# A change to a kernel

A Trainium2 kernel in raw Bass. Each change is traced through the code before it is run; then its result is given, and at the end why.

## The inputs

From the reference program:

~~~python
kernel_name = 'mk_macaron_d2_jaxref_r8_bc55f7'
~~~

The reference program's inputs, by name, type and shape:

~~~text
L0_attn_x: float32 [8, 512, 128]
L0_attn_Wq: float32 [1024, 128]
L0_attn_Wk: float32 [1024, 128]
L0_attn_Wv: float32 [1024, 128]
L0_attn_Wo: float32 [128, 1024]
L0_attn_bo: float32 [128]
L0_ffn_w_gate: float32 [352, 128]
L0_ffn_w_up: float32 [352, 128]
L0_ffn_w_down: float32 [128, 352]
L1_attn_w_qkv: float32 [6, 128, 384]
L1_attn_w_out: float32 [6, 128, 128]
L1_attn_b_out: float32 [6, 128]
L1_attn_gamma: float32 [6, 128]
L1_attn_beta: float32 [6, 128]
L1_ffn_Wg: float32 [8, 128]
L1_ffn_W1: float32 [8, 256, 128]
L1_ffn_W2: float32 [8, 256, 128]
L1_ffn_W3: float32 [8, 128, 256]
~~~

## The kernel

This version passes the check below. Parts that the changes do not touch are left out, as marked.

~~~python
from contextlib import ExitStack
import concourse.bass as bass
# ... lines 3 to 8 stand in the diff
ds = bass.ds
P = 128
NB = 8
TPB = 4
SEQ = TPB * P
NT = NB * TPB
HEADS, DH = 16, 64
PAIRS = HEADS // 2
UPP = 2 * TPB
INTER = 352
INTER_PAD = 384
BLK = 16
E = 8
EH = 256
# ... lines 23 to 28 stand in the diff
class Chain:
    def __init__(self, eng, sem, base=0):
        self.eng, self.sem, self.base, self.n = eng, sem, base, 0
    def link(self, ins):
        self.n += 1
        ins.then_inc(self.sem, 1)
        self.eng.wait_ge(self.sem, self.base + self.n)
# ... lines 36 to 40 left out
        last = v.bn_stats(w["stats"][:, t, :], src[:, t, :])
# ... lines 42 to 51 left out
    for _ in range(3):
# ... lines 53 to 55 left out
def ln_apply(nc, src, dst, w, first=0):
    for t in range(src.shape[1]):
        c = slice(first + t, first + t + 1)
        last = nc.vector.tensor_scalar(dst[:, t, :], src[:, t, :], w["mean"][:, c], w["rstd"][:, c], ALU.subtract, ALU.mult)
# ... lines 60 to 70 left out
    ch.link(nc.vector.tensor_reduce(amax, blk(src), AX.X, ALU.max, apply_absolute_value=True))
# ... lines 72 to 82 left out
def ln_scratch(sb, tag, n=TPB):
    return {"stats": sb(f"{tag}_stats", [P, n, 6]), **{x: sb(f"{tag}_{x}", [P, n]) for x in ("mean", "gap", "var", "rstd", "tmp")}}
class Scope:
    def __init__(self, nc, ctx, tag):
        self.nc, self.ctx, self.tag = nc, ctx, tag
    def sb(self, name, shape, dt=F32):
        return self.ctx.enter_context(self.nc.sbuf_tensor(f"{self.tag}_{name}", shape, dt))
    def bank(self, name, n=1):
        shape = [P, 512] if n == 1 else [P, n, 512]
        return self.ctx.enter_context(self.nc.psum_tensor(f"{self.tag}_{name}", shape, F32))
    def sem(self, name):
        return self.ctx.enter_context(self.nc.semaphore(f"{self.tag}_{name}"))
def load_stage(nc, mem, dram):
    with ExitStack() as ctx:
# ... lines 97 to 105 left out
        zeroed, loaded, chain, q_done, dq_done, turned = (
            s.sem(n) for n in ("zeroed", "loaded", "chain", "q_done", "dq_done", "turned"))
        REST = INTER - 2 * P
        with nc.Block() as block:
            @block.sync
            def _(sp):
                sp.wait_ge(zeroed, 2)
                for i, name in enumerate(("w_gate", "w_up")):
                    dst = wgu[:, i * INTER_PAD:(i + 1) * INTER_PAD].rearrange("p (j k) -> p j k", k=P)
                    sp.dma_start(dst[:, 0:2, :], dram[name][0:2 * P, :].rearrange("(j p) k -> p j k", p=P)).then_inc(loaded, 16)
                    sp.dma_start(dst[0:REST, 2, :], dram[name][2 * P:INTER, :]).then_inc(loaded, 16)
                sp.dma_start(wd[:], dram["w_down"]).then_inc(loaded, 16)
                x_tiles = dram["x"].rearrange("b (q p) d -> p (b q) d", p=P)
# ... lines 119 to 129 stand in the diff
                act.dma_start(mem["w12T"][:, :, EH:2 * EH], dram["w2T"]).then_inc(mem["moe_w_loaded"], 16)
                act.dma_start(mem["w3T"][:], dram["w3T"].rearrange("e (j p) d -> p e j d", p=P)).then_inc(mem["moe_w_loaded"], 16)
                act.dma_start(mem["wgT"][:], dram["wgT"]).then_inc(mem["moe_w_loaded"], 16)
                act.dma_start(mem["wqkv"][:], dram["w_qkv"].rearrange("l d n -> d l n")).then_inc(mem["l1_w_loaded"], 16)
                act.dma_start(mem["wv1T"][:], dram["wv1T"].rearrange("l c d -> c l d")).then_inc(mem["l1_w_loaded"], 16)
                act.dma_start(mem["wout"][:], dram["w_out"].rearrange("l c j -> c l j")).then_inc(mem["l1_w_loaded"], 16)
                act.dma_start(mem["gammaT"][:], dram["gammaT"]).then_inc(mem["l1_w_loaded"], 16)
                act.dma_start(mem["betaT"][:], dram["betaT"]).then_inc(mem["l1_w_loaded"], 16)
                act.dma_start(mem["boutb"][:], dram["b_out"].to_broadcast([P, DEPTH, P])).then_inc(mem["l1_w_loaded"], 16)
                act.wait_ge(turned, 3)
                nc.scalar.copy(mem["wguT"][:, 0:INTER], banks[0][:, 0:INTER])
                nc.scalar.copy(mem["wguT"][:, INTER:2 * INTER], banks[1][:, 0:INTER])
                nc.scalar.copy(mem["wdT"][:], banks[2][:, 0:INTER_PAD])
            @block.gpsimd
# ... lines 144 to 150 stand in the diff
                nc.gpsimd.memset(dq_d[:, INTER:INTER_PAD], 0.0)
                pool.wait_ge(q_done, 1)
                fp4_rescale(nc, q_gu[:], sc_gu[:], dq_gu[:])
                pool.wait_ge(q_done, 2)
                fp4_rescale(nc, q_d[:], sc_d[:], dq_d[:, 0:INTER]).then_inc(dq_done, 1)
            @block.vector
            def _(dve):
                for i in range(2):
                    last = nc.vector.memset(wgu[96:P, i * INTER_PAD + 2 * P:(i + 1) * INTER_PAD], 0.0).then_inc(zeroed, 1)
                for e in range(E):
                    nc.vector.memset(mem["rank"][:, e:e + 1], float(E - e))
                dve.wait_ge(loaded, 80)
                ch = Chain(dve, chain)
                fp4_grid(nc, ch, wgu[:], q_gu[:], sc_gu[:], w)
                nc.vector.sem_inc(q_done, 1)
                fp4_grid(nc, ch, wd[:], q_d[:], sc_d[:], w)
                nc.vector.sem_inc(q_done, 1)
                dve.wait_ge(mem["x_loaded"], 16 * NB)
            @block.tensor
            def _(pe):
                pe.wait_ge(dq_done, 2)
                for i, src in enumerate((dq_gu[:, 0:INTER_PAD], dq_gu[:, INTER_PAD:], dq_d[:])):
                    for j in range(3):
                        last = nc.tensor.transpose(banks[i][:, j * P:(j + 1) * P], src[:, j * P:(j + 1) * P], mem["ident"][:])
                    last.then_inc(turned, 1)
def ffn_stage(nc, mem, tag):
    UT = 2
    UPG = 4
    GT = UT * UPG
    UNITS = NT // UT
    with ExitStack() as ctx:
# ... lines 182 to 190 left out
        silu, h = (s.sb(n, [P, UT, INTER]) for n in ("silu", "h"))
# ... lines 192 to 204 left out
        with nc.Block() as block:
            @block.vector
            def _(dve):
                def x_part(g, ch):
# ... lines 209 to 213 left out
                def add(n):
                    dve.wait_ge(down_done, n + 1)
                    xt = mem["x"][:, ds(((n + UNITS - 1) & (UNITS - 1)) * UT, UT), :]
# ... lines 217 to 238 left out
            def _(pool):
                nc.gpsimd.memset(hq[0][:, :, INTER:INTER_PAD], 0.0).then_inc(padded, 1)
                nc.gpsimd.memset(hq[1][:], 0.0).then_inc(hq_done, 1)
                def x_part(g):
# ... lines 243 to 262 left out
            def _(act):
# ... lines 264 to 287 left out
            def _(pe):
# ... lines 289 to 294 left out
                def turn(g):
# ... lines 296 to 301 left out
                            last = nc.tensor.transpose(turn_x[:, t * P:(t + 1) * P], xq[:, c:c + P], mem["ident"][:])
# ... lines 303 to 322 left out
                with pe.Fori(0, NT // GT // 2) as gg:
                    for k in range(2):
                        g = gg * 2 + k
                        for v in range(UPG):
                            n = g * UPG + v
                            pe.wait_ge(h_done, n + 1)
                            if v == UPG - 1:
                                pe.wait_ge(xqT_ready, 2 * g + 4)
                            gate_up((v + 1) % UPG, k if v < UPG - 1 else 1 - k)
                            way_down(n, v)
# ... lines 333 to 347 stand in the diff
            v1, v2, k1, ex, p1, p2 = (s.sb(n, [P, NT]) for n in ("v1", "v2", "k1", "ex", "p1", "p2"))
            l_done, l_out, gap_done, ex_done = (s.sem(n) for n in ("l_done", "l_out", "gap_done", "ex_done"))
        with nc.Block() as block:
            @block.vector
            def _(dve):
                with dve.Fori(0, NB // 2) as g:
                    for k in range(2):
                        b = g * 2 + k
                        ch = Chain(dve, chain, b * LN_LINKS)
                        dve.wait_ge(t_done, b + 1)
                        layer_norm(nc, ch, mem["x"][:, ds(b * TPB, TPB), :], xn[k][:], lnw)
                        nc.vector.sem_inc(xn_done, 1)
# ... lines 360 to 363 left out
                rank = mem["rank"][:].unsqueeze(1).to_broadcast(wide)
                v = nc.vector
                dve.wait_ge(l_out, NB)
# ... lines 367 to 375 left out
                v.tensor_tensor(v2[:], v2[:], v1[:], ALU.subtract).then_inc(gap_done, 1)
# ... lines 377 to 379 left out
                ch.link(v.scalar_tensor_tensor(out=p2[:], in0=ex[:], scalar=0.5, in1=p1[:], op0=ALU.mult, op1=ALU.mult))
                ch.link(v.tensor_scalar(p1[:], p1[:], 0.5, None, ALU.mult))
                ch.link(v.tensor_tensor(is1[:], is1[:], bc(p1[:]), ALU.mult))
                ch.link(v.tensor_tensor(is2[:], is2[:], bc(p2[:]), ALU.mult))
# ... lines 384 to 396 stand in the diff
                                           logit_bank[k][:, 0:TPB * E].rearrange("p (t e) -> p t e", e=E)).then_inc(l_out, 1)
# ... lines 398 to 419 stand in the diff
                            last.then_inc(l_done, 1)
# ... lines 421 to 429 stand in the diff
        pT = [s.sb(f"pT{i}", [P, 2, TPB, SEQ]) for i in range(2)]
        oT = [s.sb(f"oT{i}", [P, SEQ]) for i in range(2)]
        nmax, esum, rinv = (s.sb(n, [P, 4]) for n in ("nmax", "esum", "rinv"))
        score = [s.bank(f"score{i}") for i in range(2)]
# ... lines 434 to 461 stand in the diff
                    dve.wait_ge(s_done, n + 1)
# ... lines 463 to 626 stand in the diff
        silu = [s.sb(f"silu{i}", [P, SEQ]) for i in range(2)]
        gT = [s.sb(f"gT{i}", [P, SEQ]) for i in range(4)]
        h1 = [s.bank(f"h1_{i}") for i in range(2)]
        h2 = [s.bank(f"h2_{i}") for i in range(2)]
        y = [s.bank(f"y{i}") for i in range(2)]
        hid_done, silu_done, g_done, y_done, added = (s.sem(n) for n in ("hid_done", "silu_done", "g_done", "y_done", "added"))
        HALVES = EH // P
        UNITS = E * HALVES
        with nc.Block() as block:
            @block.vector
# ... lines 637 to 643 stand in the diff
                    for u in range(UNITS):
                        e, j = divmod(u, HALVES)
                        gated(b * UNITS + u + 1, u + 1)
                        if j == HALVES - 1:
                            dve.wait_ge(y_done, b * E + e + 1)
                            dve.wait_ge(added, b * E + e + 2)
                            for t in range(TPB):
                                xt = mem["x"][:, ds(b * TPB + t, 1), :]
                                last = nc.vector.scalar_tensor_tensor(
                                    out=xt, in0=y[e % 2][:, t * P:(t + 1) * P].unsqueeze(1),
                                    scalar=mem["we"][:, ds(b * TPB + t, 1), e], in1=xt, op0=ALU.mult, op1=ALU.add)
                            last.then_inc(added, 1)
            @block.scalar
# ... lines 657 to 663 stand in the diff
                    for u in range(UNITS):
                        silu_half(b * UNITS + u + 2, u + 2)
            @block.tensor
# ... lines 667 to 676 stand in the diff
                    for u in range(UNITS):
                        e, j = divmod(u, HALVES)
                        pe.wait_ge(g_done, b * UNITS + u + 1)
                        hidden(b if u < UNITS - 2 else (b + 1) & (NB - 1), u + 2)
                        if j == 0:
                            pe.wait_ge(added, b * E + e + 1)
# ... lines 683 to 688 left out
def linear_attn_stage(nc, mem, tag):
    with ExitStack() as ctx:
# ... lines 691 to 704 left out
        (chain, xn_done, th_done, hT_done, q_done, k_done, qmax_done, kmax_done, eq_done, ek_done, inv_done, et_done,
         eqT_done, m_done, ms_done, g_done, gs_done, f_done, fs_done, o_done, y_done, biased) = (s_.sem(n) for n in (
# ... lines 707 to 713 left out
        with nc.Block() as block:
            @block.vector
            def _(dve):
                ch = Chain(dve, chain)
                for b in range(0, NB, 2):
                    pair = slice(b * TPB, (b + 2) * TPB)
# ... lines 720 to 733 left out
                for s in SLOTS:
# ... lines 735 to 750 left out
                    first = s + 2 + s % 2
# ... lines 752 to 759 left out
                for b in range(NB):
                    xb = mem["x"][:, batch(b), :]
                    nc.vector.tensor_tensor(xb, xb, ya[:, batch(b), :], ALU.add)
            @block.gpsimd
            def _(pool):
                pool.wait_ge(mem["l1_w_loaded"], 16 * 6)
                for s in range(STEPS):
                    pool.wait_ge(xn_done, s + 1)
                    yb = ya[:, batch(s), :]
                    nc.gpsimd.tensor_tensor(yb, yb, mem["boutb"][:, s // NB, :].unsqueeze(1).to_broadcast([P, TPB, P]), ALU.add)\
                      .then_inc(biased, 1)
            @block.scalar
            def _(act):
                act.wait_ge(mem["l1_w_loaded"], 16 * 6)
                for s in SLOTS:
# ... lines 775 to 777 left out
                    if live(s + 1):
                        l = (s + 1) // NB
                        act.wait_ge(th_done, s + 2)
                        nc.scalar.activation(hT[(s + 1) % 6][:], th[:], ACT.Identity, bias=mem["betaT"][:, l:l + 1],
                                             scale=mem["gammaT"][:, l:l + 1]).then_inc(hT_done, 1)
# ... lines 783 to 801 left out
            def _(pe):
# ... lines 803 to 820 left out
                            last = nc.tensor.transpose(th[:, tiles[t]], xn[(s + 1) % 4][:, t, :], mem["ident"][:])
# ... lines 822 to 836 left out
                            last = nc.tensor.transpose(etb[:, tiles[t]], eq[(s - 1) % 2][:, tiles[t]], mem["ident"][:])
# ... lines 838 to 851 left out
def store_stage(nc, mem, out):
    with ExitStack() as ctx:
        stored = Scope(nc, ctx, "st").sem("stored")
        out_tiles = out.rearrange("b (q p) d -> p (b q) d", p=P)
        with nc.Block() as block:
            @block.sync
# ... lines 858 to 888 stand in the diff
            run[name]()
STAGES = ("load", "ffn0", "norm0", "attn", "ffn1", "norm1", "moe0", "lin", "norm2", "moe1", "store")
def lay_out(inputs):
    import numpy as np
# ... lines 893 to 904 left out
def kernel(**inputs):
# ... lines 906 to 909 left out
    dram = {n: nc.dram_tensor(f"in_{n}", a.shape, mybir.dt.from_np(a.dtype), kind="ExternalInput").ap()
# ... lines 911 to 915 left out
~~~

## The check

Each version is built for the chip and then run in the instruction-level simulator with its race detector on. The run must end, and the outputs must be finite and agree with the reference within bounds. A version can fail by a data race, a semaphore race, a deadlock, NaN or inf, wrong values, a read of memory that it has not written, or a refusal by the build. The simulator fills memory that was never written with NaN and refuses most reads of bytes that still belong to an earlier tile. The race detector takes semaphore waits and drains, with what follows from them, as order. Queue order serves between TensorE's matmuls and transposes, except in the row-tile case below; on another engine it does not order a compute instruction's write after an earlier compute instruction's read, whatever the distance. It also counts as data races, when nothing orders them, two engines on one PSUM bank and 32-partition quadrant, reads included; two matmuls from different row tiles of one tiling mode into one bank and quadrant; and two Pool instructions in which different Q7 cores both read or both write the same 16 partitions, the cores being counted from each operand's start partition. A wait on an engine's compute instruction covers its earlier compute instructions. Most reads of SBUF or PSUM bytes last written under another tensor's name are refused, padding included.

## Change 1, to the kernel above

~~~diff
--- before.py
+++ after.py
@@ -3,6 +3,7 @@
 from concourse import mybir
 F32 = mybir.dt.float32
 I32 = mybir.dt.int32
+F16 = mybir.dt.float16
 ALU = mybir.AluOpType
 ACT = mybir.ActivationFunctionType
 AX = mybir.AxisListType
@@ -23,6 +24,8 @@
 DEPTH = 6
 LN_EPS = 1e-5
 SM_EPS = 1e-10
+W_ATTN = 64.0
+W_MOE = 256.0
 EXP_MASK = 0x7F800000
 RSQRT_SEED = float(0x5F3759DF)
 ROUND_TO_HALF = 1.5 * 2.0 ** 22
@@ -119,11 +122,10 @@
                 for b in range(NB):
                     sp.dma_start(mem["x"][:, b * TPB:(b + 1) * TPB, :], x_tiles[:, b * TPB:(b + 1) * TPB, :])\
                       .then_inc(mem["x_loaded"], 16)
-                for name in ("wqT", "wkT", "wvT"):
-                    sp.dma_start(mem[name][:], dram[name]).then_inc(mem["attn_w_loaded"], 16)
+                for i, name in enumerate(("wqT", "wkT", "wvT")):
+                    sp.dma_start(mem["w_attn"][:, i, :], dram[name]).then_inc(mem["attn_w_loaded"], 16)
                 sp.dma_start(mem["woT"][:], dram["woT"].rearrange("(g k) n -> k g n", k=P)).then_inc(mem["attn_w_loaded"], 16)
-                for t in range(TPB):
-                    sp.dma_start(mem["bo4"][:, t * P:(t + 1) * P], dram["bo"]).then_inc(mem["attn_w_loaded"], 16)
+                sp.dma_start(mem["bo"][:], dram["bo"].to_broadcast([P, P])).then_inc(mem["attn_w_loaded"], 16)
             @block.scalar
             def _(act):
                 act.dma_start(mem["w12T"][:, :, 0:EH], dram["w1T"]).then_inc(mem["moe_w_loaded"], 16)
@@ -144,7 +146,6 @@
             def _(pool):
                 ident = mem["ident"]
                 nc.gpsimd.memset(ident[:], 0.0).then_inc(dq_done, 1)
-                nc.gpsimd.memset(mem["ones"][:], 1.0)
                 pool.wait_ge(dq_done, 1)
                 nc.gpsimd.affine_select(out=ident[:], in_=ident[:], compare_op=ALU.not_equal, fill=1.0, base=0,
                                         pattern=[[-1, P]], channel_multiplier=1)
@@ -333,15 +334,16 @@
                             if v == 1:
                                 turn(g + 1)
                 way_down(UNITS, UPG)
-def norm_stage(nc, mem, tag, gating):
+def norm_stage(nc, mem, tag, gating, splits, w_loaded=None):
     with ExitStack() as ctx:
         s = Scope(nc, ctx, tag)
         lnw = ln_scratch(s.sb, "ln")
         xn = [s.sb(f"xn{i}", [P, TPB, P]) for i in range(2)]
         turned = [s.bank(f"turned{i}") for i in range(2)]
-        chain, xn_done, t_done, xT_done = (s.sem(n) for n in ("chain", "xn_done", "t_done", "xT_done"))
+        chain, xn_done, t_done, x_hi, x_lo, w_scaled, w_hi = (
+            s.sem(n) for n in ("chain", "xn_done", "t_done", "x_hi", "x_lo", "w_scaled", "w_hi"))
+        xTb = [s.sb(f"xTb{i}", [P, SEQ]) for i in range(2)]
         if gating:
-            xTb = [s.sb(f"xTb{i}", [P, SEQ]) for i in range(2)]
             logit_bank = [s.bank(f"logit{i}") for i in range(2)]
             wide = [P, NT, E]
             logits, rest, is1, is2, key = (s.sb(n, wide) for n in ("logits", "rest", "is1", "is2", "key"))
@@ -384,13 +386,20 @@
                 ch.link(v.tensor_tensor(mem["we"][:], is1[:], is2[:], ALU.add))
             @block.scalar
             def _(act):
+                if splits:
+                    act.wait_ge(*w_loaded)
+                for src, hi, lo, scale in splits:
+                    nc.scalar.mul(src, src, scale).then_inc(w_scaled, 1)
+                for i, (src, hi, lo, scale) in enumerate(splits):
+                    act.wait_ge(w_scaled, i + 1)
+                    nc.scalar.copy(hi, src).then_inc(w_hi, 1)
                 with act.Fori(0, NB // 2) as g:
                     for k in range(2):
                         b = g * 2 + k
                         act.wait_ge(t_done, b + 3)
-                        if gating:
-                            nc.scalar.copy(xTb[k][:], turned[k][:])
-                        nc.scalar.copy(mem["xT"][:, ds(b * SEQ, SEQ)], turned[k][:]).then_inc(xT_done, 1)
+                        act.wait_ge(x_lo, b + 1)
+                        nc.scalar.copy(xTb[k][:], turned[k][:])
+                        nc.scalar.copy(mem["xT"][:, 0, ds(b * SEQ, SEQ)], turned[k][:]).then_inc(x_hi, 1)
                         if gating:
                             act.wait_ge(l_done, b + 1)
                             nc.scalar.copy(logits[:, ds(b * TPB, TPB), :],
@@ -398,22 +407,35 @@
                 if gating:
                     act.wait_ge(gap_done, 1)
                     nc.scalar.activation(ex[:], v2[:], ACT.Exp).then_inc(ex_done, 1)
+            @block.gpsimd
+            def _(pool):
+                for i, (src, hi, lo, scale) in enumerate(splits):
+                    pool.wait_ge(w_hi, i + 1)
+                    nc.gpsimd.tensor_tensor(lo, src, hi, ALU.subtract)
+                nc.gpsimd.sem_inc(x_lo, 2)
+                with pool.Fori(0, NB // 2) as g:
+                    for k in range(2):
+                        b = g * 2 + k
+                        pool.wait_ge(x_hi, b + 3)
+                        cols = ds(b * SEQ, SEQ)
+                        nc.gpsimd.tensor_tensor(mem["xT"][:, 1, cols], xTb[k][:], mem["xT"][:, 0, cols], ALU.subtract)\
+                          .then_inc(x_lo, 1)
             @block.tensor
             def _(pe):
                 nc.tensor.sem_inc(t_done, 2)
-                nc.tensor.sem_inc(xT_done, 2)
+                nc.tensor.sem_inc(x_hi, 2)
                 if gating:
                     pe.wait_ge(mem["moe_w_loaded"], 64)
                 with pe.Fori(0, NB // 2) as g:
                     for k in range(2):
                         b = g * 2 + k
                         pe.wait_ge(xn_done, b + 1)
-                        pe.wait_ge(xT_done, b + 1)
+                        pe.wait_ge(x_hi, b + 1)
                         for t in range(TPB):
                             last = nc.tensor.transpose(turned[k][:, t * P:(t + 1) * P], xn[k][:, t, :], mem["ident"][:])
                         last.then_inc(t_done, 1)
                         if gating:
-                            pe.wait_ge(xT_done, b + 3)
+                            pe.wait_ge(x_hi, b + 3)
                             for t in range(TPB):
                                 last = nc.tensor.matmul(logit_bank[k][:, t * E:(t + 1) * E], xTb[k][:, t * P:(t + 1) * P],
                                                         mem["wgT"][:], start=True, stop=True)
@@ -421,9 +443,11 @@
 def attn_stage(nc, mem, tag):
     with ExitStack() as ctx:
         s = Scope(nc, ctx, tag)
-        xTb = s.sb("xTb", [P, SEQ])
-        qz = [s.sb(f"qz{i}", [P, 2, SEQ]) for i in range(2)]
-        kT = [s.sb(f"kT{i}", [P, SEQ]) for i in range(2)]
+        xb = s.sb("xb", [P, 2, SEQ], F16)
+        qs = [s.sb(f"qs{i}", [P, 2, SEQ], F16) for i in range(2)]
+        whole = [s.sb(f"whole_{n}", [P, SEQ]) for n in "qk"]
+        part = [s.sb(f"part_{n}", [P, 2, SEQ], F16) for n in "qk"]
+        kk = [s.sb(f"kk{i}", [P, 2, 2, SEQ], F16) for i in range(2)]
         vv = [s.sb(f"v{i}", [P, TPB, P]) for i in range(4)]
         ee = [s.sb(f"exp{i}", [P, SEQ]) for i in range(2)]
         pn = [s.sb(f"pn{i}", [P, SEQ]) for i in range(2)]
@@ -434,28 +458,58 @@
         turn = [s.bank(f"turn{i}") for i in range(2)]
         proj = [s.bank(f"proj{i}") for i in range(2)]
         pv, out = s.bank("pv"), s.bank("out")
-        (zeroed, xT_copied, s_done, max_done, exp_done, chain, rinv_done, pn_done, t_done, t_out, proj_done, proj_out,
-         pv_done, pv_out, out_done, out_free, pool_turn) = (s.sem(n) for n in (
-             "zeroed", "xT_copied", "s_done", "max_done", "exp_done", "chain", "rinv_done", "pn_done", "t_done", "t_out",
-             "proj_done", "proj_out", "pv_done", "pv_out", "out_done", "out_free", "pool_turn"))
+        (zeroed, x_copied, s_done, max_done, exp_done, chain, rinv_done, pn_done, t_done, t_out_act, t_out_dve, proj_done,
+         hi_done, lo_done, stacked, v_out, pv_done, pv_out, out_done, biased, x_added, pool_turn) = (s.sem(n) for n in (
+             "zeroed", "x_copied", "s_done", "max_done", "exp_done", "chain", "rinv_done", "pn_done", "t_done", "t_out_act",
+             "t_out_dve", "proj_done", "hi_done", "lo_done", "stacked", "v_out", "pv_done", "pv_out", "out_done", "biased",
+             "x_added", "pool_turn"))
         UPB = PAIRS * UPP
-        LOOK = 2
+        LOOK = 3
+        BY_ACT, BY_DVE = (0, 3, 6), (1, 2, 4, 5, 7)
+        halves = (slice(0, DH), slice(DH, P))
+        XY = [(0, 0), (0, 1), (1, 0)]
+        def turned_out(engine, copy, n, p, i):
+            engine.wait_ge(t_done, n + 1)
+            head, qt = divmod(i, TPB)
+            copy(pT[p % 2][:, head, :, qt * P:(qt + 1) * P], turn[i % 2][:].rearrange("p (t q) -> p t q", q=P))\
+                .then_inc(t_out_act if i in BY_ACT else t_out_dve, 1)
         with nc.Block() as block:
             @block.gpsimd
             def _(pool):
-                nc.gpsimd.memset(qz[0][:], 0.0).then_inc(zeroed, 1)
-                nc.gpsimd.memset(qz[1][:], 0.0).then_inc(zeroed, 1)
                 def normalise(n, i):
                     pool.wait_ge(rinv_done, n + 1)
-                    pool.wait_ge(t_done, n + 1)
-                    nc.gpsimd.sem_inc(pool_turn, 1)
+                    if not isinstance(n, int):
+                        pool.wait_ge(t_done, n - 1)
+                        nc.gpsimd.sem_inc(pool_turn, 1)
                     nc.gpsimd.tensor_scalar(pn[i % 2][:], ee[i % 2][:], rinv[:, i % 4:i % 4 + 1], 1.0, ALU.mult, ALU.mult)\
                       .then_inc(pn_done, 1)
-                nc.gpsimd.sem_inc(pn_done, 2)
+                def low(g, which):
+                    pool.wait_ge(hi_done, 2 * g + 1 + which)
+                    nc.gpsimd.sem_inc(pool_turn, 1)
+                    nc.gpsimd.tensor_tensor(part[which][:, 1, :], whole[which][:], part[which][:, 0, :], ALU.subtract).then_inc(lo_done, 1)
+                nc.gpsimd.memset(vv[3][:], 0.0).then_inc(zeroed, 1)
+                nc.gpsimd.sem_inc(biased, 1)
+                low(0, 0)
+                low(0, 1)
+                nc.gpsimd.memset(pT[1][:], 0.0).then_inc(zeroed, 1)
                 normalise(0, 0)
+                normalise(1, 1)
                 with pool.Fori(0, NB) as b:
-                    for u in range(UPB):
-                        normalise(b * UPB + u + 1, u + 1)
+                    for p in range(PAIRS):
+                        g = b * PAIRS + p
+                        for i in range(UPP):
+                            u = p * UPP + i
+                            normalise(b * UPB + u + 2, u + 2)
+                            if i == 0:
+                                low(g + 1, 0)
+                            if i == 1:
+                                low(g + 1, 1)
+                            if p == 3 and i == 6:
+                                pool.wait_ge(x_added, b + 1)
+                                nc.gpsimd.sem_inc(pool_turn, 1)
+                                xt = mem["x"][:, ds(b * TPB, TPB), :]
+                                nc.gpsimd.tensor_tensor(xt, xt, mem["bo"][:].unsqueeze(1).to_broadcast([P, TPB, P]), ALU.add)\
+                                  .then_inc(biased, 1)
             @block.vector
             def _(dve):
                 def neg_max(n, i):
@@ -463,164 +517,207 @@
                     nc.vector.tensor_reduce(nmax[:, i % 4:i % 4 + 1], score[i % 2][:], AX.X, ALU.max, negate=True)\
                       .then_inc(max_done, 1)
                 def inv_sum(n, i):
-                    dve.wait_ge(exp_done, n + 1 + 2)
+                    dve.wait_ge(exp_done, n + 1)
                     c = slice(i % 4, i % 4 + 1)
                     nc.vector.tensor_scalar(esum[:, c], esum[:, c], SM_EPS, None, ALU.add).then_inc(chain, 1)
                     dve.wait_ge(chain, n + 1)
                     nc.vector.reciprocal(rinv[:, c], esum[:, c]).then_inc(rinv_done, 1)
-                nc.vector.sem_inc(t_out, 2)
+                def stack_q(g, pair):
+                    dve.wait_ge(lo_done, 2 * g + 1)
+                    for head in range(2):
+                        for i, rows in enumerate((halves[head], halves[1 - head])):
+                            last = nc.vector.tensor_copy(qs[pair % 2][rows, head, :], part[0][halves[head], i, :])
+                    last.then_inc(stacked, 1)
+                def stack_k(g, pair):
+                    dve.wait_ge(lo_done, 2 * g + 2)
+                    for head in range(2):
+                        for rows in halves:
+                            last = nc.vector.tensor_copy(kk[pair % 2][rows, head, :, :], part[1][halves[head], :, :])
+                    last.then_inc(stacked, 1)
+                def values_out(g, pair):
+                    dve.wait_ge(pv_done, g + 2)
+                    nc.vector.tensor_copy(oT[pair % 2][:], pv[:]).then_inc(pv_out, 1)
+                def add_x(n, b):
+                    dve.wait_ge(out_done, n)
+                    dve.wait_ge(biased, n)
+                    xt = mem["x"][:, ds(b * TPB, TPB), :]
+                    nc.vector.tensor_tensor(xt, out[:].rearrange("p (t d) -> p t d", d=P), xt, ALU.add).then_inc(x_added, 1)
+                nc.vector.tensor_copy(xb[:], mem["xT"][:, :, 0:SEQ]).then_inc(x_copied, 1)
+                nc.vector.memset(oT[0][:], 0.0).then_inc(zeroed, 1)
+                nc.vector.memset(out[:], 0.0).then_inc(zeroed, 1)
+                nc.vector.sem_inc(t_out_dve, 1)
                 nc.vector.sem_inc(pv_out, 1)
-                nc.vector.sem_inc(out_free, 1)
+                stack_q(0, 0)
+                stack_k(0, 0)
                 neg_max(0, 0)
                 neg_max(1, 1)
                 inv_sum(0, 0)
+                neg_max(2, 2)
+                inv_sum(1, 1)
                 with dve.Fori(0, NB) as b:
                     for p in range(PAIRS):
+                        g = b * PAIRS + p
                         for i in range(UPP):
                             u = p * UPP + i
                             n = b * UPB + u
                             neg_max(n + LOOK, u + LOOK)
-                            inv_sum(n + 1, u + 1)
-                            dve.wait_ge(t_done, n + 1 + 2)
-                            head, qt = divmod(i, TPB)
-                            nc.vector.tensor_copy(pT[p % 2][:, head, :, qt * P:(qt + 1) * P],
-                                                  turn[i % 2][:].rearrange("p (t q) -> p t q", q=P)).then_inc(t_out, 1)
-                        if p:
-                            dve.wait_ge(pv_done, b * PAIRS + p)
-                            nc.vector.tensor_copy(oT[(p - 1) % 2][:], pv[:]).then_inc(pv_out, 1)
-                    dve.wait_ge(pv_done, b * PAIRS + PAIRS)
-                    nc.vector.tensor_copy(oT[(PAIRS - 1) % 2][:], pv[:]).then_inc(pv_out, 1)
-                    dve.wait_ge(out_done, b + 1)
-                    xb = mem["x"][:, ds(b * TPB, TPB), :]
-                    nc.vector.tensor_tensor(xb, out[:].rearrange("p (t d) -> p t d", d=P), xb, ALU.add).then_inc(out_free, 1)
+                            inv_sum(n + 2, u + 2)
+                            if i in BY_DVE:
+                                turned_out(dve, nc.vector.tensor_copy, n, p, i)
+                            if i == 2:
+                                stack_q(g + 1, p + 1)
+                            if i == 3:
+                                stack_k(g + 1, p + 1)
+                            if i == 6 and p == PAIRS - 2:
+                                dve.wait_ge(proj_done, 3 * g + 6)
+                                nc.vector.tensor_copy(xb[:], mem["xT"][:, :, ds(((b + 1) & (NB - 1)) * SEQ, SEQ)])\
+                                  .then_inc(x_copied, 1)
+                            if i == 0 and p == 2:
+                                add_x(b + 1, (b + NB - 1) & (NB - 1))
+                        values_out(g - 1, p - 1)
+                values_out(NB * PAIRS - 1, PAIRS - 1)
+                add_x(NB + 1, NB - 1)
             @block.scalar
             def _(act):
                 def exp(n, i):
                     act.wait_ge(max_done, n + 1)
-                    act.wait_ge(pn_done, n + 1)
+                    if i >= 2:
+                        act.wait_ge(pn_done, n - 1)
                     c = slice(i % 4, i % 4 + 1)
                     nc.scalar.activation(ee[i % 2][:], score[i % 2][:], ACT.Exp, bias=nmax[:, c], accum_out=esum[:, c])\
                       .then_inc(exp_done, 1)
-                def q_out(m, pair):
-                    act.wait_ge(proj_done, m + 1)
-                    bank = proj[(3 * pair) % 2]
-                    nc.scalar.mul(qz[pair % 2][0:DH, 0, :], bank[0:DH, :], DH ** -0.5)
-                    nc.scalar.mul(qz[pair % 2][DH:P, 1, :], bank[DH:P, :], DH ** -0.5).then_inc(proj_out, 1)
-                def k_out(m, pair):
-                    act.wait_ge(proj_done, m + 2)
-                    nc.scalar.copy(kT[pair % 2][:], proj[(3 * pair + 1) % 2][:]).then_inc(proj_out, 1)
-                def v_out(m, pair):
-                    act.wait_ge(proj_done, m + 3)
-                    nc.scalar.copy(vv[pair % 4][:].rearrange("p t d -> p (t d)"), proj[(3 * pair + 2) % 2][:])\
-                      .then_inc(proj_out, 1)
-                nc.scalar.sem_inc(exp_done, 2)
-                nc.scalar.sem_inc(proj_out, 2)
-                nc.scalar.copy(xTb[:], mem["xT"][:, 0:SEQ]).then_inc(xT_copied, 1)
-                act.wait_ge(zeroed, 2)
-                q_out(0, 0)
-                k_out(0, 0)
-                v_out(0, 0)
-                exp(0, 0)
-                exp(1, 1)
+                def high(g, which, bank):
+                    act.wait_ge(proj_done, 3 * g + 1 + which)
+                    scale = (DH ** -0.5 / W_ATTN, 1.0 / W_ATTN)[which]
+                    nc.scalar.mul(whole[which][:], bank[:], scale)
+                    nc.scalar.mul(part[which][:, 0, :], bank[:], scale).then_inc(hi_done, 1)
+                def values_in(g, pair):
+                    act.wait_ge(proj_done, 3 * g + 3)
+                    nc.scalar.mul(vv[pair % 4][:].rearrange("p t d -> p (t d)"), proj[(3 * pair + 2) % 2][:], 1.0 / W_ATTN)\
+                      .then_inc(v_out, 1)
+                nc.scalar.sem_inc(t_out_act, 1)
+                high(0, 0, proj[0])
+                high(0, 1, proj[1])
+                values_in(0, 0)
+                for i in range(LOOK):
+                    exp(i, i)
                 with act.Fori(0, NB) as b:
                     for p in range(PAIRS):
-                        m = (b * PAIRS + p + 1) * 3
+                        g = b * PAIRS + p
                         for i in range(UPP):
                             u = p * UPP + i
-                            exp(b * UPB + u + LOOK, u + LOOK)
-                            if p == PAIRS - 1 and i == 0:
-                                nc.scalar.copy(xTb[:], mem["xT"][:, ds(((b + 1) & (NB - 1)) * SEQ, SEQ)]).then_inc(xT_copied, 1)
+                            n = b * UPB + u
+                            exp(n + LOOK, u + LOOK)
+                            if i in BY_ACT:
+                                turned_out(act, nc.scalar.copy, n, p, i)
+                            if i == 0:
+                                high(g + 1, 0, proj[(3 * p + 3) % 2])
                             if i == 1:
-                                q_out(m, p + 1)
-                            if i == 3:
-                                k_out(m, p + 1)
-                            if i == 5:
-                                v_out(m, p + 1)
+                                high(g + 1, 1, proj[(3 * p + 4) % 2])
+                            if i == 4:
+                                values_in(g + 1, p + 1)
             @block.tensor
             def _(pe):
                 def scores(n, u):
                     pair, i = divmod(u, UPP)
                     head, qt = divmod(i, TPB)
-                    pe.wait_ge(exp_done, n + 1)
-                    nc.tensor.matmul(score[u % 2][:], qz[pair % 2][:, head, qt * P:(qt + 1) * P], kT[pair % 2][:],
-                                     start=True, stop=True).then_inc(s_done, 1)
-                def project(m, pair, which):
+                    if u >= 2:
+                        pe.wait_ge(exp_done, n - 1)
+                    for i in range(2):
+                        last = nc.tensor.matmul(score[u % 2][:], qs[pair % 2][:, head, qt * P:(qt + 1) * P],
+                                                kk[pair % 2][:, head, i, :], start=(i == 0), stop=(i == 1))
+                    last.then_inc(s_done, 1)
+                def project(g, pair, which):
                     cols = slice((pair % PAIRS) * P, (pair % PAIRS + 1) * P)
                     bank = proj[(3 * pair + which) % 2]
-                    pe.wait_ge(proj_out, m + which + 1)
+                    if pair > 0:
+                        if which == 0:
+                            pe.wait_ge(hi_done, 2 * g)
+                        elif which == 1:
+                            pe.wait_ge(v_out, g)
+                    if which == 2:
+                        pe.wait_ge(hi_done, 2 * g + 1)
+                    w = mem["w_attn16"][:, which]
                     if which < 2:
-                        last = nc.tensor.matmul(bank[:], mem[("wqT", "wkT")[which]][:, cols], xTb[:], start=True, stop=True)
+                        for i, (w_part, x_part) in enumerate(XY):
+                            last = nc.tensor.matmul(bank[:], w[:, w_part, cols], xb[:, x_part, :], start=(i == 0), stop=(i == 2))
                     else:
                         for t in range(TPB):
-                            last = nc.tensor.matmul(bank[:, t * P:(t + 1) * P], xTb[:, t * P:(t + 1) * P], mem["wvT"][:, cols],
-                                                    start=True, stop=True)
+                            tile = slice(t * P, (t + 1) * P)
+                            for i, (x_part, w_part) in enumerate(XY):
+                                last = nc.tensor.matmul(bank[:, tile], xb[:, x_part, tile], w[:, w_part, cols],
+                                                        start=(i == 0), stop=(i == 2))
                     last.then_inc(proj_done, 1)
                 def values(pair, j):
                     kt, head = divmod(j, 2)
-                    rows = slice(head * DH, (head + 1) * DH)
-                    return nc.tensor.matmul(pv[rows, :], vv[pair % 4][:, kt, rows], pT[pair % 2][:, head, kt, :],
+                    rows = halves[head]
+                    last = nc.tensor.matmul(pv[rows, :], vv[pair % 4][:, kt, rows], pT[pair % 2][:, head, kt, :],
                                             start=(kt == 0), stop=(kt == TPB - 1))
+                    if j == UPP - 1:
+                        last.then_inc(pv_done, 1)
                 def output(pair):
                     for t in range(TPB):
-                        last = nc.tensor.matmul(out[:, t * P:(t + 1) * P], oT[pair % 2][:, t * P:(t + 1) * P],
-                                                mem["woT"][:, pair, :], start=False, stop=(pair == PAIRS - 1),
-                                                skip_group_check=True)
+                        tile = slice(t * P, (t + 1) * P)
+                        last = nc.tensor.matmul(out[:, tile], oT[pair % 2][:, tile], mem["woT"][:, pair % PAIRS, :],
+                                                start=(pair == 0 and t == 0), stop=(pair % PAIRS == PAIRS - 1), skip_group_check=True)
                     return last
-                pe.wait_ge(mem["attn_w_loaded"], 16 * 8)
-                nc.tensor.sem_inc(t_done, 2)
-                pe.wait_ge(xT_copied, 1)
+                def turn_bank_free(g, i):
+                    ahead, j = (0, i - 2) if i >= 2 else (len(BY_ACT), i - 2 + UPP)
+                    if j in BY_ACT:
+                        pe.wait_ge(t_out_act, len(BY_ACT) * g + 2 + BY_ACT.index(j) - (len(BY_ACT) if i < 2 else 0))
+                    else:
+                        pe.wait_ge(t_out_dve, len(BY_DVE) * g + 2 + BY_DVE.index(j) - (len(BY_DVE) if i < 2 else 0))
+                def pair_turned(g):
+                    pe.wait_ge(t_out_act, len(BY_ACT) * g + 1)
+                    pe.wait_ge(t_out_dve, len(BY_DVE) * g + 1)
+                VALUES = {1: (0,), 2: (1, 2), 4: (3, 4), 6: (5, 6), 7: (7,)}
+                pe.wait_ge(x_copied, 1)
                 for which in range(3):
                     project(0, 0, which)
-                pe.wait_ge(proj_out, 2 + 3)
-                scores(0, 0)
-                scores(1, 1)
+                pe.wait_ge(stacked, 2)
+                for i in range(LOOK):
+                    scores(i, i)
+                pe.wait_ge(zeroed, 4)
                 with pe.Fori(0, NB) as b:
                     for p in range(PAIRS):
-                        done = b * PAIRS + p
-                        m = (done + 1) * 3
+                        g = b * PAIRS + p
                         for i in range(UPP):
                             u = p * UPP + i
                             n = b * UPB + u
                             if i == UPP - LOOK:
-                                pe.wait_ge(proj_out, m + 2 + 2)
+                                pe.wait_ge(stacked, 2 * g + 4)
                             scores(n + LOOK, u + LOOK)
-                            pe.wait_ge(pn_done, n + 1 + 2)
-                            pe.wait_ge(t_out, n + 1)
+                            pe.wait_ge(pn_done, n + 1)
+                            turn_bank_free(g, i)
                             for t in range(TPB):
                                 last = nc.tensor.transpose(turn[u % 2][:, t * P:(t + 1) * P], pn[u % 2][:, t * P:(t + 1) * P],
                                                            mem["ident"][:])
                             last.then_inc(t_done, 1)
                             if i == 0:
-                                if p == 0:
-                                    pe.wait_ge(out_free, b + 1)
-                                    nc.tensor.matmul(out[:], mem["ones"][0:1, :], mem["bo4"][:], start=True, stop=False,
-                                                     skip_group_check=True)
-                                else:
-                                    pe.wait_ge(t_out, b * UPB + p * UPP + 2)
-                                    pe.wait_ge(pv_out, done)
-                            if p:
-                                last = values(p - 1, i)
-                                if i == UPP - 1:
-                                    last.then_inc(pv_done, 1)
+                                if p == PAIRS - 1:
+                                    pe.wait_ge(x_copied, b + 2)
+                                project(g + 1, p + 1, 0)
+                                project(g + 1, p + 1, 1)
                             if i == 1:
-                                if p == PAIRS - 1:
-                                    pe.wait_ge(xT_copied, b + 2)
-                                project(m, p + 1, 0)
+                                pair_turned(g)
+                                pe.wait_ge(pv_out, g + 1)
                             if i == 3:
-                                project(m, p + 1, 1)
-                            if i == 4 and p >= 2:
-                                pe.wait_ge(pv_out, done)
-                                output(p - 2)
+                                project(g + 1, p + 1, 2)
+                            for j in VALUES.get(i, ()):
+                                values(p - 1, j)
                             if i == 5:
-                                project(m, p + 1, 2)
-                    pe.wait_ge(pv_out, b * PAIRS + PAIRS)
-                    output(PAIRS - 2)
-                    pe.wait_ge(t_out, b * UPB + UPB + 2)
-                    for i in range(UPP):
-                        last = values(PAIRS - 1, i)
-                    last.then_inc(pv_done, 1)
-                    pe.wait_ge(pv_out, b * PAIRS + PAIRS + 1)
-                    output(PAIRS - 1).then_inc(out_done, 1)
+                                if p == 2:
+                                    pe.wait_ge(x_added, b + 1)
+                                last = output(p - 2)
+                                if p == 1:
+                                    last.then_inc(out_done, 1)
+                pe.wait_ge(pv_out, NB * PAIRS + 1)
+                output(PAIRS - 2)
+                pair_turned(NB * PAIRS)
+                for j in range(UPP):
+                    values(PAIRS - 1, j)
+                pe.wait_ge(pv_out, NB * PAIRS + 2)
+                output(PAIRS - 1).then_inc(out_done, 1)
 def moe_stage(nc, mem, tag):
     with ExitStack() as ctx:
         s = Scope(nc, ctx, tag)
@@ -637,7 +734,8 @@
             def _(dve):
                 def gated(n, u):
                     dve.wait_ge(silu_done, n + 1)
-                    nc.vector.tensor_tensor(gT[u % 4][:], silu[u % 2][:], h2[u % 2][:], ALU.mult).then_inc(g_done, 1)
+                    nc.vector.scalar_tensor_tensor(out=gT[u % 4][:], in0=h2[u % 2][:], scalar=1.0 / W_MOE, in1=silu[u % 2][:],
+                                                   op0=ALU.mult, op1=ALU.mult).then_inc(g_done, 1)
                 nc.vector.sem_inc(added, 2)
                 gated(0, 0)
                 with dve.Fori(0, NB) as b:
@@ -657,7 +755,7 @@
             def _(act):
                 def silu_half(n, u):
                     act.wait_ge(hid_done, n + 1)
-                    nc.scalar.activation(silu[u % 2][:], h1[u % 2][:], ACT.Silu).then_inc(silu_done, 1)
+                    nc.scalar.activation(silu[u % 2][:], h1[u % 2][:], ACT.Silu, scale=1.0 / W_MOE).then_inc(silu_done, 1)
                 silu_half(0, 0)
                 silu_half(1, 1)
                 with act.Fori(0, NB) as b:
@@ -667,10 +765,11 @@
             def _(pe):
                 def hidden(b, u):
                     e, j = divmod(u % UNITS, HALVES)
-                    x_b = mem["xT"][:, ds(b * SEQ, SEQ)]
-                    nc.tensor.matmul(h1[u % 2][:], mem["w12T"][:, e, j * P:(j + 1) * P], x_b, start=True, stop=True)
-                    nc.tensor.matmul(h2[u % 2][:], mem["w12T"][:, e, EH + j * P:EH + (j + 1) * P], x_b, start=True, stop=True)\
-                      .then_inc(hid_done, 1)
+                    for bank, first in ((h1[u % 2], j * P), (h2[u % 2], EH + j * P)):
+                        for i, (w_part, x_part) in enumerate(((0, 0), (0, 1), (1, 0))):
+                            last = nc.tensor.matmul(bank[:], mem["w12_16"][:, w_part, e, first:first + P],
+                                                    mem["xT"][:, x_part, ds(b * SEQ, SEQ)], start=(i == 0), stop=(i == 2))
+                    last.then_inc(hid_done, 1)
                 hidden(0, 0)
                 hidden(0, 1)
                 with pe.Fori(0, NB) as b:
@@ -858,31 +957,34 @@
             def _(sp):
                 for b in range(NB):
                     sp.dma_start(out_tiles[:, b * TPB:(b + 1) * TPB, :], mem["x"][:, b * TPB:(b + 1) * TPB, :]).then_inc(stored, 16)
-                for name, loads in (("attn_w_loaded", 8), ("moe_w_loaded", 4), ("l1_w_loaded", 6)):
+                for name, loads in (("attn_w_loaded", 5), ("moe_w_loaded", 4), ("l1_w_loaded", 6)):
                     sp.wait_ge(mem[name], 16 * loads)
                 sp.wait_ge(stored, 16 * NB)
 def macaron_kernel(nc, dram, out, stages):
     with ExitStack() as ctx:
         s = Scope(nc, ctx, "m")
         mem = {
-            "x": s.sb("x", [P, NT, P]), "xT": s.sb("xT", [P, NT * P]), "ident": s.sb("ident", [P, P]),
-            "ones": s.sb("ones", [P, P]), "rank": s.sb("rank", [P, E]),
+            "x": s.sb("x", [P, NT, P]), "xT": s.sb("xT", [P, 2, NT * P], F16), "ident": s.sb("ident", [P, P]),
+            "rank": s.sb("rank", [P, E]),
             "wguT": s.sb("wguT", [P, 2 * INTER]), "wdT": s.sb("wdT", [P, INTER_PAD]),
-            "wqT": s.sb("wqT", [P, HEADS * DH]), "wkT": s.sb("wkT", [P, HEADS * DH]), "wvT": s.sb("wvT", [P, HEADS * DH]),
-            "woT": s.sb("woT", [P, PAIRS, P]), "bo4": s.sb("bo4", [1, TPB * P]),
-            "w12T": s.sb("w12T", [P, E, 2 * EH]), "w3T": s.sb("w3T", [P, E, EH // P, P]), "wgT": s.sb("wgT", [P, E]),
+            "w_attn": s.sb("w_attn", [P, 3, HEADS * DH]), "w_attn16": s.sb("w_attn16", [P, 3, 2, HEADS * DH], F16),
+            "woT": s.sb("woT", [P, PAIRS, P]), "bo": s.sb("bo", [P, P]),
+            "w12T": s.sb("w12T", [P, E, 2 * EH]), "w12_16": s.sb("w12_16", [P, 2, E, 2 * EH], F16), "w3T": s.sb("w3T", [P, E, EH // P, P]), "wgT": s.sb("wgT", [P, E]),
             "we": s.sb("we", [P, NT, E]),
             "wqkv": s.sb("wqkv", [P, DEPTH, 3 * P]), "wv1T": s.sb("wv1T", [P, DEPTH, P]), "wout": s.sb("wout", [P, DEPTH, P]),
             "gammaT": s.sb("gammaT", [P, DEPTH]), "betaT": s.sb("betaT", [P, DEPTH]), "boutb": s.sb("boutb", [P, DEPTH, P]),
             "x_loaded": s.sem("x_loaded"), "attn_w_loaded": s.sem("attn_w_loaded"), "moe_w_loaded": s.sem("moe_w_loaded"),
             "l1_w_loaded": s.sem("l1_w_loaded"),
         }
+        w_attn, w_attn16, w12, w12_16 = (mem[n] for n in ("w_attn", "w_attn16", "w12T", "w12_16"))
+        attn_splits = [(w_attn[:, i, :], w_attn16[:, i, 0, :], w_attn16[:, i, 1, :], W_ATTN) for i in range(3)]
+        moe_splits = [(w12[:, e, :], w12_16[:, 0, e, :], w12_16[:, 1, e, :], W_MOE) for e in range(E)]
         run = {
             "load": lambda: load_stage(nc, mem, dram),
-            "ffn0": lambda: ffn_stage(nc, mem, "f0"), "norm0": lambda: norm_stage(nc, mem, "n0", False),
+            "ffn0": lambda: ffn_stage(nc, mem, "f0"), "norm0": lambda: norm_stage(nc, mem, "n0", False, attn_splits, (mem["attn_w_loaded"], 16 * 5)),
             "attn": lambda: attn_stage(nc, mem, "at"), "ffn1": lambda: ffn_stage(nc, mem, "f1"),
-            "norm1": lambda: norm_stage(nc, mem, "n1", True), "moe0": lambda: moe_stage(nc, mem, "m0"),
-            "lin": lambda: linear_attn_stage(nc, mem, "la"), "norm2": lambda: norm_stage(nc, mem, "n2", True),
+            "norm1": lambda: norm_stage(nc, mem, "n1", True, moe_splits, (mem["moe_w_loaded"], 16 * 4)), "moe0": lambda: moe_stage(nc, mem, "m0"),
+            "lin": lambda: linear_attn_stage(nc, mem, "la"), "norm2": lambda: norm_stage(nc, mem, "n2", True, []),
             "moe1": lambda: moe_stage(nc, mem, "m1"), "store": lambda: store_stage(nc, mem, out),
         }
         for name in stages:
~~~

### Trace

1. Hunks in order.
- Header: F16, W_ATTN=64, W_MOE=256.
- Load: wqT/wkT/wvT go to `w_attn`; `bo` is one broadcast DMA (5 loads, was 8); the `ones` memset goes.
- norm_stage: `splits`, xTb always; semaphores x_hi, x_lo, w_scaled, w_hi; a Pool block; xT is F16 [P,2,4096].
- attn_stage: xb, qs, whole, part, kk; LOOK=3; turn copies split between ACT and DVE; output delayed two pairs; bias added on Pool; new counts.
- moe: three fp16 matmuls per bank, 1/W_MOE in Silu and gating.
- Store waits 5; `mem` and `run` change.

2. Loads and names. `attn_w_loaded` gets 3+1+1=5 DMAs, 80, which norm0's ACT awaits (`16 * 5`) and store awaits with 5. norm1 waits 64 for four MoE loads. `bo` was copied to [1,P] slices, so it is [1,P]; the broadcast to [P,P] is like `b_out`'s. No printed line still reads the removed `ones`, `bo4` or `wqT`.

3. Space. `mem` gains w_attn16 (3\*2\*1024\*2 = 12 KiB) and w12_16 (16 KiB), and loses about 2 KiB. Its sum is about 124.3 KiB. Attn adds xb 2, qs 4, whole 4, part 4, kk 8, vv 8, ee 4, pn 4, pT 32, oT 4 = 74 KiB, about 198.4 in all, under the roughly 208 KiB that the Trainium skill gives; nearly 10 KiB remain. The linear stage's allocations are left out, so its total cannot be formed. Attn PSUM: score 2, turn 2, proj 2, pv, out = 8 banks.

4. norm splits. ACT scales src in place (w_scaled i+1), copies hi after that wait (w_hi), Pool subtracts after w_hi. norm2 passes `[]`, and `if splits` guards the None. Could ACT and Pool deadlock? Pool raises x_lo by 2 only after its splits, which need only w_hi, raised before ACT's loop. No cycle.

5. norm loop. b=0: PE has x_hi 2, transposes, t_done 3; ACT waits t_done 3 and x_lo 1, copies xTb[0] and hi, x_hi 3; Pool waits 3, x_lo 3. b=2: ACT needs x_lo 3, so Pool's read of xTb[0] has ended; PE needs x_hi 3, so turned[0] is free. b=7: PE and ACT both need 8 from x_hi and x_lo; Pool needs x_hi 10, which ACT's eight increments reach. x_hi has two incrementers, PE and ACT; ACT's first follows t_done 3, behind PE's own x_hi increment, so 3 has one composition. With gating, ACT's previous `l_done` wait covers PE's xTb reads.

6. Attn prologue. PE awaits x_copied 1, then projects q into proj[0], k into proj[1], and v into proj[0] after hi_done 1. ACT's high raises hi_done 1, 2; Pool's low raises lo_done 1, 2; DVE stacks to 2; scores 0, 1, 2 follow, the third after exp_done 1. exp(2) awaits pn_done 1, from normalise(0), which needs rinv_done 1. DVE gives inv_sum(0) before neg_max(2), so nothing circles. zeroed reaches 4: vv[3], pT[1], oT[0], out.

7. Projection banks. For pair q the banks are q%2, (q+1)%2, q%2. which 0 reuses the previous k bank: hi_done 2\*(g+1). which 1 reuses the previous v bank: v_out g+1. which 2 reuses its own q bank: hi_done 2\*(g+1)+1. At p=7 pair 8 keeps parity and `cols` wraps to 0. ACT's `proj[(3*p+3)%2]` and `(3*p+4)%2` agree.

8. Does ACT overwrite whole/part while Pool or DVE still reads? high(g+1,0) awaits proj_done 3g+4. PE issued that project after `stacked, 2 * g + 4` in the preceding pair, i.e. 2g+2 for pair g, or the prologue's 2. Both stacks of g are over, and with them low. qs and kk: stack_q(g+1) follows lo_done, hi_done and the project at i=0 of pair g, behind all scores of pair g-1 on PE. Closed by TensorE completing in program order.

9. Algebra of the stacks. qs[:, head] holds q-hi on the head's rows and q-lo on the others; kk repeats the head's k part on both halves, and two matmuls sum hi and lo of k. All four products appear. Scale 1/64 on each, DH^-0.5 on q. XY gives hi·hi, hi·lo, lo·hi in both operand orders. Shifting rows by 64 partitions in a single-input copy starts at a quadrant, with no two-input quadrant clash.

10. Softmax ring. exp(n) awaits pn_done n-1, freeing ee; normalise(n) awaits t_done n-1, freeing pn; scores(n) awaits exp_done n-1, freeing score. The four columns of nmax, esum and rinv are reused four units later, behind those same waits. n=514 is the last exp, and 513 the last normalise; each only needs pair 64, which project, high, low and stack all produce. At a middle trip n=8g+1: low(g+1,1) needs hi_done from ACT, whose exp(8g+4) needs normalise(8g+2), which Pool gave at i=0. No cycle. PE at i=5 needs the stacks, given by DVE at i=2 and 3.

11. Turn banks. At i=2 PE needs ACT's j=0: 3g+2. At i=7, j=5 is index 3 of BY_DVE: 5g+5 = 1+5g+4. At i=0, j=6: 3g+1; at i=1, j=7: 5g+1. Each is the initial 1 plus the exact count. pair_turned asks 3g+1 and 5g+1: the whole preceding pair. A turned_out write to pT[p%2] follows t_done of this pair, which PE completes after values(p-2).

12. Values and output. g=0 uses vv[3] and pT[1], zeros. pv_done becomes 1, values_out fills oT[1] with zero, pv_out 2. output(-2) multiplies oT[0], zeroed; start is False, but the bank is memset to 0, so add and overwrite agree. output(-1) gives out_done 1. DVE add_x(1, 7) adds zero to batch 7, x_added 1. At p=2 output(0) starts only at t=0: the Trainium skill states the flag clears the whole bank's written bits, so t=1..3 overwrite. oT[p%2] was filled at the end of the preceding pair, and PE's pv_out g+1 covers it.

13. Last trip. pv_out 65 = 1+64; output(6); t_out_act 193, t_out_dve 321; values(7) gives pv_done 65, pv_out 66, out_done 8+1=9. biased is 1+8=9, as add_x(9, 7) asks. Pool's bias on batch b follows x_added b+1, and DVE adds batch b after biased b+2. Batch 7 is written by DVE, then Pool, then DVE, each behind a wait.

14. xb reload. At p=6, i=6, DVE awaits proj_done 3g+6, all three projections of the batch's last pair, issued by PE at i=3 of the same pair; PE at p=7 awaits x_copied b+2. Both directions are ordered.

15. MoE. Both fp16 operands come from w12_16 and xT; six matmuls before hid_done, banks still guarded by g_done. silu(h1/256)\*(h2/256) restores the scale. One PSUM input in the gating op. w12T's in-place scaling happens once, in norm1; moe1 reuses w12_16. Legality: the GpSimd operands are all SBUF, elementwise subtraction into F16 is no reduction, and both matmul operands share a dtype.

16. Forecast: no fault found. The riskiest new access is ACT's rewrite of whole/part, closed by PE's `stacked` wait ahead of the next projection. What remains open is the unseen allocation of the linear stage and numeric bounds; the dropped lo·lo terms are about 2^-22 relative. A pass is expected.

Verdict before the run: it passes the check (chance of passing: 82 in 100).

### Result

The version passed the check.

## Why change 1 passed

A near version was refused by the build:

~~~text
ValueError: I-1760 (InstTensorTensor): ins[0], tensor 'n0_turned0', is in PSUM, which the Pool engine (nc.gpsimd) cannot read or write, and the compiler refuses it. Issue this instruction on nc.vector or nc.scalar, or give it a tensor in SBUF
  line 989, in macaron_kernel: run[name]()
  line 982, in <lambda>: "ffn0": lambda: ffn_stage(nc, mem, "f0"), "norm0": lambda: norm_stage(nc, mem, "n0", False, attn_splits, (mem["attn_w_loaded"], 16 * 5)),
  line 410, in norm_stage: @block.gpsimd
  line 421, in _: nc.gpsimd.tensor_tensor(mem["xT"][:, 1, cols], turned[k][:], mem["xT"][:, 0, cols], ALU.subtract)\
~~~

From that version to this one (the hunks that bear on the fault; 2 others are left out):

~~~diff
--- before.py
+++ after.py
@@ -343,6 +343,6 @@
         chain, xn_done, t_done, x_hi, x_lo, w_scaled, w_hi = (
             s.sem(n) for n in ("chain", "xn_done", "t_done", "x_hi", "x_lo", "w_scaled", "w_hi"))
+        xTb = [s.sb(f"xTb{i}", [P, SEQ]) for i in range(2)]
         if gating:
-            xTb = [s.sb(f"xTb{i}", [P, SEQ]) for i in range(2)]
             logit_bank = [s.bank(f"logit{i}") for i in range(2)]
             wide = [P, NT, E]
@@ -398,6 +398,6 @@
                         b = g * 2 + k
                         act.wait_ge(t_done, b + 3)
-                        if gating:
-                            nc.scalar.copy(xTb[k][:], turned[k][:])
+                        act.wait_ge(x_lo, b + 1)
+                        nc.scalar.copy(xTb[k][:], turned[k][:])
                         nc.scalar.copy(mem["xT"][:, 0, ds(b * SEQ, SEQ)], turned[k][:]).then_inc(x_hi, 1)
                         if gating:
@@ -417,11 +417,12 @@
                     for k in range(2):
                         b = g * 2 + k
-                        pool.wait_ge(x_hi, b + 1)
+                        pool.wait_ge(x_hi, b + 3)
                         cols = ds(b * SEQ, SEQ)
-                        nc.gpsimd.tensor_tensor(mem["xT"][:, 1, cols], turned[k][:], mem["xT"][:, 0, cols], ALU.subtract)\
+                        nc.gpsimd.tensor_tensor(mem["xT"][:, 1, cols], xTb[k][:], mem["xT"][:, 0, cols], ALU.subtract)\
                           .then_inc(x_lo, 1)
             @block.tensor
             def _(pe):
                 nc.tensor.sem_inc(t_done, 2)
+                nc.tensor.sem_inc(x_hi, 2)
                 if gating:
                     pe.wait_ge(mem["moe_w_loaded"], 64)
@@ -430,10 +431,10 @@
                         b = g * 2 + k
                         pe.wait_ge(xn_done, b + 1)
-                        pe.wait_ge(x_lo, b + 1)
+                        pe.wait_ge(x_hi, b + 1)
                         for t in range(TPB):
                             last = nc.tensor.transpose(turned[k][:, t * P:(t + 1) * P], xn[k][:, t, :], mem["ident"][:])
                         last.then_inc(t_done, 1)
                         if gating:
-                            pe.wait_ge(x_hi, b + 1)
+                            pe.wait_ge(x_hi, b + 3)
                             for t in range(TPB):
                                 last = nc.tensor.matmul(logit_bank[k][:, t * E:(t + 1) * E], xTb[k][:, t * P:(t + 1) * P],
@@ -445,4 +446,5 @@
         xb = s.sb("xb", [P, 2, SEQ], F16)
         qs = [s.sb(f"qs{i}", [P, 2, SEQ], F16) for i in range(2)]
+        whole = [s.sb(f"whole_{n}", [P, SEQ]) for n in "qk"]
         part = [s.sb(f"part_{n}", [P, 2, SEQ], F16) for n in "qk"]
         kk = [s.sb(f"kk{i}", [P, 2, 2, SEQ], F16) for i in range(2)]
@@ -482,12 +484,12 @@
                     nc.gpsimd.tensor_scalar(pn[i % 2][:], ee[i % 2][:], rinv[:, i % 4:i % 4 + 1], 1.0, ALU.mult, ALU.mult)\
                       .then_inc(pn_done, 1)
-                def low(g, which, bank):
+                def low(g, which):
                     pool.wait_ge(hi_done, 2 * g + 1 + which)
                     nc.gpsimd.sem_inc(pool_turn, 1)
-                    nc.gpsimd.tensor_tensor(part[which][:, 1, :], bank[:], part[which][:, 0, :], ALU.subtract).then_inc(lo_done, 1)
+                    nc.gpsimd.tensor_tensor(part[which][:, 1, :], whole[which][:], part[which][:, 0, :], ALU.subtract).then_inc(lo_done, 1)
                 nc.gpsimd.memset(vv[3][:], 0.0).then_inc(zeroed, 1)
                 nc.gpsimd.sem_inc(biased, 1)
-                low(0, 0, proj[0])
-                low(0, 1, proj[1])
+                low(0, 0)
+                low(0, 1)
                 nc.gpsimd.memset(pT[1][:], 0.0).then_inc(zeroed, 1)
                 normalise(0, 0)
@@ -500,7 +502,7 @@
                             normalise(b * UPB + u + 2, u + 2)
                             if i == 0:
-                                low(g + 1, 0, proj[(3 * p + 3) % 2])
+                                low(g + 1, 0)
                             if i == 1:
-                                low(g + 1, 1, proj[(3 * p + 4) % 2])
+                                low(g + 1, 1)
                             if p == 3 and i == 6:
                                 pool.wait_ge(x_added, b + 1)
@@ -589,5 +589,7 @@
                 def high(g, which, bank):
                     act.wait_ge(proj_done, 3 * g + 1 + which)
-                    nc.scalar.copy(part[which][:, 0, :], bank[:]).then_inc(hi_done, 1)
+                    scale = (DH ** -0.5 / W_ATTN, 1.0 / W_ATTN)[which]
+                    nc.scalar.mul(whole[which][:], bank[:], scale)
+                    nc.scalar.mul(part[which][:, 0, :], bank[:], scale).then_inc(hi_done, 1)
                 def values_in(g, pair):
                     act.wait_ge(proj_done, 3 * g + 3)
@@ -631,9 +633,9 @@
                     if pair > 0:
                         if which == 0:
-                            pe.wait_ge(lo_done, 2 * g)
+                            pe.wait_ge(hi_done, 2 * g)
                         elif which == 1:
                             pe.wait_ge(v_out, g)
                     if which == 2:
-                        pe.wait_ge(lo_done, 2 * g + 1)
+                        pe.wait_ge(hi_done, 2 * g + 1)
                     w = mem["w_attn16"][:, which]
                     if which < 2:
~~~

The new low-part subtractions run on Pool, and outside the weight splits the values they split are matmul or transpose results, which start in PSUM. A skill page gives the deciding rule: GpSimd cannot touch PSUM, and only TensorE, ScalarE and VectorE can.

The near version broke that rule at the line the message prints: `nc.gpsimd.tensor_tensor(mem["xT"][:, 1, cols], turned[k][:], ...)`, with `'n0_turned0'` as `ins[0]`. Its `low` took `bank[:]` from `proj` in the same way. The build stopped at norm0, so that second use was not run.

In this version ScalarE first copies the bank to SBUF. `nc.scalar.copy(xTb[k][:], turned[k][:])` runs in every norm, gating or not. `nc.scalar.mul(whole[which][:], bank[:], scale)` feeds `low`.

The staging buffers need their own guards. `act.wait_ge(x_lo, b + 1)` holds the rewrite of `xTb[k]` until Pool's read two batches earlier has ended. `pool.wait_ge(x_hi, b + 3)` counts past the two increments that PE now gives. For `whole`, the next projection follows PE's `stacked` wait, so both `low` calls of the earlier pair are over. PE reuses the banks that held q and k on `hi_done`, since ScalarE is their last reader.

On a chip. No chip run of this version is shown, and a pass in the simulator leaves that open.

The trace in hindsight. The forecast was right. Step 15 decided the legality point: "the GpSimd operands are all SBUF" is exactly what the near version lacked. Steps 5 and 8 closed the staging buffers: `x_lo` 3 at batch 2 for `xTb[0]`, and `stacked` 2g+2 before the projection that raises `proj_done` to 3g+4 for `whole`. No step's conclusion is false; in step 14 only the third projection is issued at i=3, the first two at i=0. Recounted, the attention scratch is 74 KiB over about 124.3 KiB, and the last counts are 193, 321, 66 and 9. The pass settles the open doubts of steps 3 and 16, the linear stage's unseen allocation and the numeric bounds, for this check only.

To carry over. When elementwise work on a matmul or transpose result moves to Pool, check that every operand is an SBUF tensor. Then check the two waits around the staging copy: the reader's wait for the copy, and the copier's wait for the last read.
